# A change to a kernel

A Trainium2 kernel in raw Bass for eight cores. Each change is traced through the code before it is run; then its result is given, and at the end why.

## The inputs

From the reference program:

~~~python
kernel_name = 'mk_sandwich_d1_jaxref_1024_1348f0'
def setup_inputs(seed: int = 0):
    np.random.seed(seed)
    _w = jnp.asarray
    def _L0_attn_setup():
        import jax, jax.numpy as jnp
        import numpy as np
        H = 16
        D = 64
        W = 256
        def _sliding_window_attn(q, k, v, S):
            B = q.shape[0]
            C = S // W
            qc = q.reshape(B, H, C, W, D)
            def window(x):
                xp = jnp.pad(x, ((0, 0), (0, 0), (W, W), (0, 0)))
                xr = xp.reshape(B, H, C + 2, W, D)
                return jnp.concatenate([xr[:, :, i:i + C] for i in range(3)], axis=3)
            kc, vc = (window(k), window(v))
            i = jnp.arange(W)[:, None]
            j = jnp.arange(3 * W)[None, :]
            band = jnp.abs(j - W - i) <= W
            kpos = jnp.arange(C)[:, None, None] * W + (j - W)[None]
            valid = band[None] & (kpos >= 0) & (kpos < S)
            scores = jnp.einsum('bhcqd,bhckd->bhcqk', qc, kc)
            scores = jnp.where(valid[None, None], scores, -jnp.inf)
            probs = jax.nn.softmax(scores, axis=-1)
            out = jnp.einsum('bhcqk,bhckd->bhcqd', probs, vc)
            return out.reshape(B, H, S, D)
        key = jax.random.key(seed)
        ks = jax.random.split(key, 7)
        B, S, E = (2, 4096, 1024)
        init = lambda k, shape: jax.random.normal(k, shape, jnp.float32) * 0.02
        return {'hidden_states': jax.random.normal(ks[0], (B, S, E), jnp.float32), 'Wq': init(ks[1], (E, E)), 'bq': init(ks[2], (E,)), 'Wk': init(ks[3], (E, E)), 'bk': init(ks[4], (E,)), 'Wv': init(ks[5], (E, E)), 'bv': init(ks[6], (E,))}
    _L0_attn_in = _L0_attn_setup()
    def _L0_ffn_setup():
        import jax, jax.numpy as jnp
        import numpy as np
        HIDDEN = 1024
        INTER = 4096
        key = jax.random.key(seed)
        k1, k2, k3, k4, k5 = jax.random.split(key, 5)
        hidden_states = jax.random.normal(k1, (4, 2048, HIDDEN), dtype=jnp.float32)
        W1 = jax.random.normal(k2, (HIDDEN, INTER), dtype=jnp.float32) * (1.0 / np.sqrt(HIDDEN))
        b1 = jax.random.normal(k3, (INTER,), dtype=jnp.float32) * 0.02
        W2 = jax.random.normal(k4, (INTER, HIDDEN), dtype=jnp.float32) * (1.0 / np.sqrt(INTER))
        b2 = jax.random.normal(k5, (HIDDEN,), dtype=jnp.float32) * 0.02
        return {'hidden_states': hidden_states, 'W1': W1, 'b1': b1, 'W2': W2, 'b2': b2}
    _L0_ffn_in = _L0_ffn_setup()
    _d = {
        "L0_attn_hidden_states": _L0_attn_in["hidden_states"],
        "L0_attn_Wq": _L0_attn_in["Wq"],
        "L0_attn_bq": _L0_attn_in["bq"],
        "L0_attn_Wk": _L0_attn_in["Wk"],
        "L0_attn_bk": _L0_attn_in["bk"],
        "L0_attn_Wv": _L0_attn_in["Wv"],
        "L0_attn_bv": _L0_attn_in["bv"],
        "L0_ffn_W1": _L0_ffn_in["W1"],
        "L0_ffn_b1": _L0_ffn_in["b1"],
        "L0_ffn_W2": _L0_ffn_in["W2"],
        "L0_ffn_b2": _L0_ffn_in["b2"],
    }
    _x0 = _d["L0_attn_hidden_states"]
    _d["L0_attn_hidden_states"] = jax.random.normal(jax.random.fold_in(jax.random.key(seed), 1), (4, 8192, 1024), dtype=_x0.dtype)
    del _x0
    return _d
~~~

## The kernel

This version passes the check below. Parts that the changes do not touch are left out, as marked.

~~~python
import numpy as np
import ml_dtypes
import concourse.bass as bass
import concourse.mybir as mybir
from concourse.bass_utils import run_bass_kernel_spmd
F32 = mybir.dt.float32
BF16 = mybir.dt.bfloat16
AX = mybir.AxisListType.X
ALU = mybir.AluOpType
ACT = mybir.ActivationFunctionType
E = 1024
H = 16
D = 64
SEQ = 8192
TOK = 4096
HT = TOK + 256
FIRST = 2
NKT = FIRST + HT // 128
NGRP = NKT // 4
NQUAD = TOK // 512
NU = NQUAD * 8
RING = 8
VRING = 12
VW = H * 65
EPS = 1e-5
INTER = 4096
NST = TOK // 512
ARENA = 16512
PAIR_OF = {3: 0, 4: 1, 2: 2, 7: 2, 0: 3, 5: 3, 1: 4, 6: 4}
PAIR_TILES = {0: (3,), 1: (4,), 2: (2, 7), 3: (0, 5), 4: (1, 6)}
MASKED = {0: (384, 512, 0), 1: (0, 128, 128), 2: (256, 512, 0), 3: (0, 256, 0), 4: (128, 384, 0)}
def q_range(t):
    return max(0, t - 4), min(3, t)
def first_key(g, i):
    return max(i, FIRST - 4 * g)
def q_tiles(g):
    return [q for q in range(4 * g - 2, 4 * g + 2) if 0 <= q < 4 * NQUAD]
def ring_runs(tile, n):
    out = []
    done = 0
    while done < n:
        slot = (tile + done) % RING
        run = min(n - done, RING - slot)
        out.append((done * 128, slot * 128, run * 128))
        done += run
    return out
def tiles_of(g):
    return range(max(FIRST, 4 * g), 4 * g + 4)
def halves(name):
    return [("pj", name, 0), ("pj", name, 1)]
def kq(g, c):
    return halves(("k", g, c)) + (halves(("q", g, c)) if q_tiles(g) else [])
def vee(g, half):
    return [p for t in tiles_of(g) for p in halves(("v", t, half))]
BATCHES = [(2, 2), (4, 2), (6, 2)] + [(4 * g, 4) for g in range(2, NGRP)]
BATCH_OF = {t: n for n, (t0, m) in enumerate(BATCHES) for t in range(t0, t0 + m)}
def norm(n):
    t0, m = BATCHES[n]
    tiles = range(t0, t0 + m)
    return ([(kind, t) for t in tiles for kind in ("l0", "l1")] + [("rs", n), ("nm", n)] +
            [(kind, t) for t in tiles for kind in ("ap", "tr")])
def turned(n):
    t0, m = BATCHES[n]
    return [("pt", t, half) for t in range(t0, t0 + m) for half in range(2)]
def prelude():
    return (norm(0) + turned(0) + norm(1) + kq(0, 0) + kq(0, 1) + turned(1) + norm(2) +
            kq(0, 2) + turned(2) + kq(1, 0) + kq(1, 1))
PREP = ("a0", "a1", "am", "ax", "b0", "b1", "bn", "st")
def slot_order():
    first, last = -7, 5 * (NU - 1) + 11
    extra = {s: [] for s in range(first, last)}
    def spread(parts, s0, s1):
        for i, part in enumerate(parts):
            extra[s0 + i * (s1 - s0) // len(parts)].append(part)
    spread(kq(1, 2) + vee(0, 0) + kq(0, 3) + kq(1, 3) + vee(1, 0), -7, 6)
    late = vee(0, 1) + vee(1, 1)
    parts = []
    for c in range(4, 8):
        parts += kq(0, c) + kq(1, c) + late[len(late) * (c - 4) // 8 * 2:len(late) * (c - 3) // 8 * 2]
    spread(parts, 6, 25)
    spread(vee(2, 0) + vee(2, 1), 26, 43)
    for i in range(4):
        extra[-6 + i] += [("l0", 8 + i), ("l1", 8 + i)]
        extra[2 * i].append(("ap", 8 + i))
        extra[3 + 2 * i].append(("tr", 8 + i))
    extra[-2] += [("rs", BATCH_OF[8]), ("nm", BATCH_OF[8])]
    for w in range(NQUAD):
        s0 = 40 * w
        for c in range(8):
            if w > 0:
                k0, k1, q0, q1 = kq(w + 1, c)
                for i, part in enumerate((k0, k1, q0, q1)):
                    extra[s0 + 5 * c - 14 + i].append(part)
        g = w + 2
        if w > 0 and g < NGRP:
            parts = vee(g, 0) + vee(g, 1)
            for i in range(8):
                extra[s0 + 5 + 5 * i].append(parts[2 * i])
                extra[s0 + 6 + 5 * i].insert(0, parts[2 * i + 1])
            lead = 10 if w > 1 else 0
            for i in range(4):
                t = 4 * g + i
                extra[s0 - lead - 26 + 5 * i].append(("l0", t))
                extra[s0 - lead - 25 + 5 * i].append(("l1", t))
                extra[s0 - lead - 9 + 2 * i].append(("ap", t))
                extra[s0 - lead - 7 + 2 * i].append(("tr", t))
            extra[s0 - lead - 10] += [("rs", BATCH_OF[4 * g]), ("nm", BATCH_OF[4 * g])]
    for k in range(4):
        s0 = 245 + 14 * k
        extra[s0 - 2].append(("ld", 0, k))
        for i, step in enumerate(PREP):
            extra[s0 + 4 + (3 * i + 1) // 2].append((step, 0, k))
    for i in range(16):
        extra[50 + 11 * i].append(("cast", i % 2 + 1, i // 2))
    for s, piece in ((270, 6), (273, 7), (288, 4), (290, 5), (292, 0), (294, 2), (308, 1), (309, 3)):
        extra[s].append(("w1", piece))
    for s, piece in ((303, 0), (304, 2), (322, 1), (322, 3)):
        extra[s].append(("w2l", piece))
    spread([p for ci in H_EARLY for p in halves(("h", 0, ci))], 305, last)
    order = []
    for s in range(first, last):
        u, p = divmod(s + 7, 5)
        if u < NU:
            order.append(("S", u, p))
        u, p = divmod(s, 5)
        if 0 <= u < NU:
            order.append(("T", u, p))
        u, r = divmod(s - 7, 5)
        if 0 <= u < NU and r < 4:
            order += [("PV", u, 2 * r), ("PV", u, 2 * r + 1)]
        if s % 5 == 3 and (s + 2) // 5 < NU:
            order.append(("mT", (s + 2) // 5))
        order += extra[s]
    return order
H_EARLY = [24, 25, 26, 27, 28, 29, 30, 31, 16, 17, 18, 19]
H_FIRST = H_EARLY + [20, 21, 22, 23] + [4 * k + i for k in (0, 2, 1, 3) for i in range(4)]
W2_FIRST = [4 * k + i for k in (0, 2, 1, 3, 4, 5, 6, 7) for i in range(4)]
def ffn_order():
    order = []
    for s in range(NST):
        if s > 0:
            order.append(("f1", s - 1, 3))
        for i, ci in enumerate(H_FIRST if s == 0 else range(32)):
            if i >= len(H_EARLY) or s > 0:
                order.append(("h", s, ci))
            if s > 0 and i == 1:
                order.append(("f2", s - 1, 3))
            step_of, m = (i - len(H_EARLY), 5) if s == 0 else (i, 8)
            if s + 1 < NST and step_of >= 0:
                k, r = divmod(step_of, m)
                if r == 0:
                    order.append(("ld", s + 1, k))
                if r == m // 2:
                    order += [(step, s + 1, k) for step in PREP[:4]]
                if r == m - 1:
                    order += [(step, s + 1, k) for step in PREP[4:]]
        if s + 1 < NST:
            order.append(("xt", s + 1))
        for tt in range(4):
            order.append(("w2", s, tt))
            if tt < 3 or s + 1 == NST:
                order += [("f1", s, tt), ("f2", s, tt)]
    return order
def build_program():
    nc = bass.Bass("TRN2", target_bir_lowering=False)
    x_d = nc.dram_tensor("x", [HT, E], F32, kind="ExternalInput")
    wk_d = nc.dram_tensor("wk", [8, 128, E], F32, kind="ExternalInput")
    wq_d = nc.dram_tensor("wq", [8, 128, E], F32, kind="ExternalInput")
    wv_d = nc.dram_tensor("wv", [2, 128, 4096], F32, kind="ExternalInput")
    w1_d = nc.dram_tensor("w1", [8, 128, 4096], F32, kind="ExternalInput")
    w2_d = nc.dram_tensor("w2", [8, 128, 4096], F32, kind="ExternalInput")
    bq_d = nc.dram_tensor("bq", [128, 8], F32, kind="ExternalInput")
    bk_d = nc.dram_tensor("bk", [128, 8], F32, kind="ExternalInput")
    b1_d = nc.dram_tensor("b1", [128, 32], F32, kind="ExternalInput")
    bv_d = nc.dram_tensor("bv", [128, E], F32, kind="ExternalInput")
    b2_d = nc.dram_tensor("b2", [128, E], F32, kind="ExternalInput")
    masks_d = nc.dram_tensor("masks", [128, 512], BF16, kind="ExternalInput")
    ident_d = nc.dram_tensor("ident", [128, 128], BF16, kind="ExternalInput")
    o_d = nc.dram_tensor("o", [TOK, E], F32, kind="ExternalOutput")
    ctx_d = nc.dram_tensor("ctx", [TOK, E], F32, kind="Internal")
    x2_d = nc.dram_tensor("x2", [TOK, E], F32, kind="Internal")
    w1b_d = nc.dram_tensor("w1b", [8, 128, 4096], BF16, kind="Internal")
    w2b_d = nc.dram_tensor("w2b", [8, 128, 4096], BF16, kind="Internal")
    top = ARENA
    def place(name, shape, dtype, at=None):
        nonlocal top
        size = shape[1] * (4 if dtype == F32 else 2)
        if at is None:
            at = top
            top += (size + 31) // 32 * 32
        return nc.alloc_sbuf_tensor_at(name, shape, dtype, offset=at)
    ident = place("ident_sb", [128, 128], BF16)
    ones = place("ones_sb", [128, 128], BF16)
    masks = place("masks_sb", [128, 512], BF16)
    bk = place("bk_sb", [128, 8], F32)
    bq = place("bq_sb", [128, 8], F32)
    bqs = place("bqs_sb", [128, 8], F32)
    b1 = place("b1_sb", [128, 32], F32)
    b2 = place("b2_sb", [128, E], F32)
    eps = place("eps_sb", [128, 1], F32)
    st = place("st_sb", [128, 48], F32)
    mv = place("mv_sb", [128, 8], F32)
    lv = place("lv_sb", [128, 4], F32)
    rs = place("rs_sb", [128, 4], F32)
    nm = place("nm_sb", [128, 4], F32)
    neg = place("neg_sb", [128, 48], F32)
    rl = place("rl_sb", [128, 8], F32)
    pst = place("pst_sb", [128, 36], F32)
    pmv = place("pmv_sb", [128, 6], F32)
    plv = place("plv_sb", [128, 3], F32)
    prs = place("prs_sb", [128, 3], F32)
    pnm = place("pnm_sb", [128, 3], F32)
    nma = place("nma_sb", [128, 32], F32)
    fnm = place("fnm_sb", [128, 2], F32)
    r1 = top
    r2 = r1 + 65536
    rh = r2 + 49152
    r3 = rh + 16384
    r4 = r3 + 32768
    r5 = r4 + 28672
    assert r5 + 12288 <= nc.sbuf_usable_end
    wk = place("wk_sb", [128, 8192], BF16, r1)
    wq = place("wq_sb", [128, 8192], BF16, r1 + 16384)
    wv = place("wv_sb", [128, 8192], BF16, r1 + 32768)
    xnT = [place(f"xnT_sb{i}", [128, 4096], BF16, at) for i, at in enumerate((r1 + 49152, r1 + 57344, rh))]
    kT = place("kT_sb", [128, 8 * RING * 128], BF16, r2)
    qT = place("qT_sb", [128, 8 * RING * 128], BF16, r2 + 16384)
    pT = [place("pT_sb0", [128, 5120], BF16, r2 + 32768), place("pT_sb1", [128, 5120], BF16, r5)]
    cx = [place(f"cx_sb{i}", [128, 512], F32, r2 + 43008 + 2048 * i) for i in range(3)]
    xe = [place(f"xe_sb{i}", [128, E], F32, r2 + 32768 + 4096 * i) for i in range(4)]
    v_sb = place("v_sb", [128, VRING * VW], BF16, r3)
    bv = place("bv_sb", [128, E], F32, r3 + 24960)
    mT = [place(f"mT_sb{i}", [128, 512], BF16, r3 + 29056 + 1024 * i) for i in range(2)]
    x_sb = [place(f"x_sb{i}", [128, E], F32, r4 + 4096 * i) for i in range(4)]
    xn = [place(f"xn_sb{i}", [128, E], BF16, r4 + 16384 + 2048 * i) for i in range(4)]
    mh = [place(f"mh_sb{i}", [128, 512], BF16, r5 + 10240 + 1024 * i) for i in range(2)]
    w1 = place("w1_sb", [128, 32768], BF16, r1)
    w2a = place("w2a_sb", [128, 24576], BF16, r2)
    w2b = place("w2b_sb", [128, 8192], BF16, r3 + 16384)
    ha = place("ha_sb", [128, 8192], BF16, rh)
    hb = place("hb_sb", [128, 8192], BF16, r3)
    x2 = [place(f"x2_sb{i}", [128, E], F32, r4 + 4096 * i) for i in range(2)]
    cl = place("cl_sb", [128, E], F32, r4 + 8192)
    xn2 = [place(f"xn2_sb{i}", [128, E], BF16, r4 + 12288 + 2048 * i) for i in range(4)]
    x2T = place("x2T_sb", [128, 4096], BF16, r4 + 20480)
    f_sb = [place(f"f_sb{i}", [128, E], F32, r5 + 4096 * i) for i in range(2)]
    xo = place("xo_sb", [128, E], F32, r5 + 8192)
    def x_of(t):
        return xe[t - 4] if 4 <= t < 8 else x_sb[t % 4]
    def h_of(ci):
        return hb[:, ci * 512:ci * 512 + 512] if ci < 16 else ha[:, (ci - 16) * 512:(ci - 15) * 512]
    def w2_of(ic):
        return w2a[:, ic * 1024:ic * 1024 + 1024] if ic < 24 else w2b[:, (ic - 24) * 1024:(ic - 23) * 1024]
    ps = nc.alloc_psum_tensor("ps", [128, 4096], F32)
    ps_S = ps[:, 0:1024]
    ps_T = ps[:, 1024:2048]
    ps_V = [ps[:, 2048 + 512 * i:2048 + 512 * i + 260] for i in range(2)]
    ps_J = [ps[:, 3072 + 512 * i:3584 + 512 * i] for i in range(2)]
    ps_h = [ps[:, 512 * i:512 * (i + 1)] for i in range(4)]
    ps_f = [ps[:, 2048 + 1024 * i:3072 + 1024 * i] for i in range(2)]
    sem = nc.alloc_semaphore
    s_const = sem("const_loaded")
    s_wk = [sem(f"wk_loaded{c}") for c in range(8)]
    s_wq = [sem(f"wq_loaded{c}") for c in range(8)]
    s_wv = [sem(f"wv_loaded{c}") for c in range(2)]
    s_set = sem("constants_set")
    s_x = [sem(f"x_loaded{i}") for i in range(4)]
    s_xe = [sem(f"x_early_loaded{i}") for i in range(4)]
# ... lines 269 to 323 left out
    pre = prelude()
    order = pre + slot_order()
    forder = ffn_order()
    use, filled, emptied = {}, {}, {}
    n_a = n_v = 0
    for it in order:
        name = it[1] if it[0] == "pj" else it if it[0] == "mT" else None
        if name is None:
            continue
        if name not in use:
            use[name] = len(use)
        if it[0] == "mT" or it[2] == 1:
            filled[name] = len(filled) + 1
            if name[0] == "v":
# ... lines 338 to 348 left out
    h_user = {n: name for name, n in h_no.items()}
    h_last = {s: max(n for it, n in h_no.items() if it[1] == s) + 1 for s in range(NST)}
    def pair_no(u, p):
        return 5 * u + p + 1
    def prep_no(s, k):
        return 4 * s + k
    def turned_x(g):
        return [(s_ta, 4 * g + 2), (s_tv, 4 * g + 2)] if g < 2 else [
            (s_xt[g % 3][i], 16 * (g // 3 + g % 3 // 2)) for i in range(4)]
    def turn_view(t, half):
        g, i = divmod(t, 4)
        return xnT[g][:].rearrange("p (c t) -> p c t", c=8)[:, 4 * half:4 * half + 4, 128 * i:128 * i + 128]
    def turn_bank(t, half):
        n = t % 2 * 2 + half
        return ps[:, 512 * n:512 * n + 512]
    def x_loaded(t):
        if 4 <= t < 8:
            return s_xe[t - 4], 16
        return s_x[t % 4], 16 * max(1, t // 4 - (1 if t % 4 < FIRST else 0))
    def tensor_program(pe):
        pe.wait_ge(s_const, 16 * 5)
        pe.wait_ge(s_set, 5)
        for it in order:
            kind = it[0]
            if kind == "S":
# ... lines 374 to 485 left out
                                       wv[:, hv * 4096 + e8 * 512:hv * 4096 + e8 * 512 + 512],
                                       start=(e8 == 0), stop=(e8 == 7))
                    else:
                        w = wk if name[0] == "k" else wq
                        c = name[2]
                        qts = q_tiles(g)
                        a = (qts[0] - 4 * g + 2) * 128 if name[0] == "q" else (tiles_of(g)[0] - 4 * g) * 128
                        m = 128 * len(qts if name[0] == "q" else tiles_of(g))
                        mm = pe.matmul(out[:, 0:m], w[:, c * 1024 + e8 * 128:c * 1024 + e8 * 128 + 128],
                                       xnT[g % 3][:, e8 * 512 + a:e8 * 512 + a + m],
                                       start=(e8 == 0), stop=(e8 == 7))
                    if e8 == 0 and n >= 2:
                        mm._wait_ge(*emptied[user[n - 2]])
                if half == 1:
                    mm.then_inc(s_pj, 1)
        pe.wait_ge(s_ex, 5 * NU)
        pe.wait_ge(s_mx, 5 * NU)
        for it in forder:
            kind, s = it[0], it[1]
            if kind == "h":
                ci = it[2]
                n = h_no[it]
                if s == 0 and ci % 4 == 0:
                    pe.wait_ge(s_w1[ci // 4], 16)
                if s > 0 and ci == 0:
                    pe.wait_ge(s_x2t, 64 * (s + 1))
                for e8 in range(8):
                    mm = pe.matmul(ps_h[n % 4], w1[:, ci * 1024 + e8 * 128:ci * 1024 + e8 * 128 + 128],
                                   x2T[:, e8 * 512:e8 * 512 + 512], start=(e8 == 0), stop=(e8 == 7))
                    if e8 == 0 and n >= 4:
                        mm._wait_ge(*h_done[h_user[n - 4]])
                mm.then_inc(s_h, 1)
            elif kind == "w2":
                tt = it[2]
                n = 4 * s + tt
                if n == 0:
                    pe.wait_ge(s_cx, 2 * NU)
                if n == 1:
                    pe.wait_ge(s_ja, n_a)
                    pe.wait_ge(s_jv, n_v)
                if n >= 2:
                    pe.wait_ge(s_f0, n - 1)
                ics = W2_FIRST if s == 0 else range(32)
                for i, ic in enumerate(ics):
                    if n == 0 and i % 4 == 0:
                        pe.wait_ge(s_w2[ic // 4], 16)
                    for eh in range(2):
                        mm = pe.matmul(ps_f[n % 2][:, 512 * eh:512 * eh + 512],
                                       h_of(ic)[:, tt * 128:tt * 128 + 128],
                                       w2_of(ic)[:, eh * 512:eh * 512 + 512],
                                       start=(i == 0), stop=(i == 31))
                        if tt == 0 and eh == 0:
                            mm._wait_ge(*h_done[("h", s, ic)])
                mm.then_inc(s_w, 1)
    def vector_program(v):
        v.memset(ones[:], 1.0).then_inc(s_set, 1)
        v.memset(eps[:], EPS).then_inc(s_set, 1)
        v.memset(mh[0][:], 0.0).then_inc(s_set, 1)
        v.memset(mh[1][:], 0.0).then_inc(s_set, 1)
        v.memset(v_sb[:].rearrange("p (s d) -> p s d", d=65)[:, :, 64:65], 1.0).then_inc(s_set, 1)
        def prepare(it):
            kind, s, k = it
            n = prep_no(s, k)
            xt = x2[n % 2]
            if kind == "a0":
                v.bn_stats(pst[:, 0:6], cl[:, 0:512])._wait_ge(s_cl, 16 * (n + 1)).then_inc(s_p1, 1)
            elif kind == "a1":
                v.bn_stats(pst[:, 6:12], cl[:, 512:1024])._wait_ge(s_cl, 16 * (n + 1)).then_inc(s_p1, 1)
                v.bn_aggr(pmv[:, 0:2], pst[:, 0:12])._wait_ge(s_p1, 4 * n + 2).then_inc(s_p2, 1)
            elif kind == "am":
                v.scalar_tensor_tensor(nma[:, n:n + 1], pmv[:, 0:1], -1.0, prs[:, 0:1],
                                       op0=ALU.mult, op1=ALU.mult)._wait_ge(s_p4, 2 * n + 1).then_inc(s_p5, 1)
            elif kind == "ax":
                v.wait_ge(s_x2[n % 2], 16 * (n // 2 + 1))
                v.scalar_tensor_tensor(xt[:], cl[:], prs[:, 0:1], xt[:],
                                       op0=ALU.mult, op1=ALU.add)._wait_ge(s_p4, 2 * n + 1).then_inc(s_xa, 1)
            elif kind == "b0":
                v.bn_stats(pst[:, 12:18], xt[:, 0:512])._wait_ge(s_xa, n + 1).then_inc(s_p1, 1)
            elif kind == "b1":
                v.bn_stats(pst[:, 18:24], xt[:, 512:1024])._wait_ge(s_xa, n + 1).then_inc(s_p1, 1)
                v.bn_aggr(pmv[:, 2:4], pst[:, 12:24])._wait_ge(s_p1, 4 * n + 4).then_inc(s_p2, 1)
            elif kind == "bn":
                v.scalar_tensor_tensor(pnm[:, 1:2], pmv[:, 2:3], -1.0, prs[:, 1:2],
                                       op0=ALU.mult, op1=ALU.mult)._wait_ge(s_p4, 2 * n + 2).then_inc(s_p5, 1)
        for it in order:
            kind = it[0]
            if kind == "l0":
                t = it[1]
                i = t % 4
                if t >= 6:
                    v.wait_ge(s_mv, t - 5)
                v.bn_stats(st[:, 12 * i:12 * i + 6], x_of(t)[:, 0:512])._wait_ge(*x_loaded(t)).then_inc(s_ln, 1)
            elif kind == "l1":
                t = it[1]
                i = t % 4
                v.bn_stats(st[:, 12 * i + 6:12 * i + 12], x_of(t)[:, 512:1024])._wait_ge(*x_loaded(t)).then_inc(s_ln, 1)
                if t >= 6:
                    v.wait_ge(s_ap, t - 5)
                v.bn_aggr(mv[:, 2 * i:2 * i + 2], st[:, 12 * i:12 * i + 12])._wait_ge(
                    s_ln, 2 * t - 2).then_inc(s_mv, 1)
            elif kind == "nm":
                n = it[1]
                t0, m = BATCHES[n]
                i = t0 % 4
                v.scalar_tensor_tensor(nm[:, i:i + m], mv[:].rearrange("p (i two) -> p i two", two=2)[:, i:i + m, 0],
                                       -1.0, rs[:, i:i + m], op0=ALU.mult, op1=ALU.mult)._wait_ge(
                    s_rs, n + 1).then_inc(s_nm, 1)
                if n == 1:
                    v.tensor_scalar_mul(bqs[:], bq[:], 0.125)._wait_ge(s_const, 16 * 5).then_inc(s_set, 1)
            elif kind == "pt" and it[2] == 1:
                t = it[1]
                v.tensor_copy(turn_view(t, 1), turn_bank(t, 1).rearrange("p (c t) -> p c t", c=4))._wait_ge(
                    s_pt, 2 * t - 2).then_inc(s_tv, 1)
            elif kind == "S":
                u, p = it[1], it[2]
                g = u // 8
                nb = neg[:, 24 * (u % 2):24 * (u % 2) + 24]
                if p < 4:
                    n = 128 * (4 - first_key(g, p) + p)
                    v.reduce_max(nb[:, 2 * p:2 * p + 2], ps_S.rearrange("p (h k) -> p h k", h=2)[:, :, 0:n],
                                 axis=AX, negate=True)._wait_ge(s_S, pair_no(u, p)).then_inc(s_mx, 1)
                else:
                    v.reduce_max(nb[:, 8:16].rearrange("p (q h) -> p h q", h=2),
                                 ps_S.rearrange("p (h q k) -> p h q k", h=2, q=4),
                                 axis=AX, negate=True)._wait_ge(s_S, pair_no(u, p)).then_inc(s_mx, 1)
                    v.tensor_tensor(nb[:, 16:24], nb[:, 0:8], nb[:, 8:16], op=ALU.min)._wait_ge(
                        s_mx, pair_no(u, p)).then_inc(s_neg, 1)
                    view = mh[u % 2][:].rearrange("p (q h c) -> p q h c", q=4, h=2)
                    both = nb[:, 16:24].rearrange("p (q h) -> p q h", h=2)
                    v.tensor_copy(view[:, :, :, 0], both)._wait_ge(s_neg, u + 1).then_inc(s_mh, 1)
                    v.scalar_tensor_tensor(view[:, :, :, 1], both, 1.0, view[:, :, :, 0], op0=ALU.mult,
                                           op1=ALU.subtract)._wait_ge(s_mh, 2 * u + 1).then_inc(s_mh, 1)
            elif kind == "PV" and it[2] % 4 == 3:
                u, hd = it[1], it[2] // 4
                n = 2 * u + hd
                pv = ps_V[hd].rearrange("p (q d) -> p q d", d=65)
                r4_ = rl[:, 4 * hd:4 * hd + 4]
                if n >= 2:
                    v.wait_ge(s_cx, n - 1)
                v.reciprocal(r4_, pv[:, :, 64])._wait_ge(s_PV, 8 * u + 4 * hd + 4).then_inc(s_rl, 1)
                if hd == 0 and u >= 3:
                    v.wait_ge(s_cd[u % 3], 16 * (u // 3))
                v.tensor_tensor(cx[u % 3][:].rearrange("p (q d) -> p q d", d=128)[:, :, 64 * hd:64 * hd + 64],
                                pv[:, :, 0:64], r4_.unsqueeze(2).to_broadcast([128, 4, 64]),
                                op=ALU.mult)._wait_ge(s_rl, n + 1).then_inc(s_cx, 1)
            elif kind == "pj" and it[2] == 1 and it[1][0] == "v":
                name = it[1]
                t, hv = name[1], name[2]
                if t == FIRST and hv == 0:
                    v.wait_ge(s_bv, 16)
                slot = v_sb[:, t % VRING * VW:t % VRING * VW + VW]
                v.tensor_tensor(slot[:, 520 * hv:520 * hv + 520].rearrange("p (h d) -> p h d", d=65)[:, :, 0:64],
                                ps_J[use[name] % 2].rearrange("p (h d) -> p h d", d=64),
                                bv[:, 512 * hv:512 * hv + 512].rearrange("p (h d) -> p h d", d=64),
                                op=ALU.add)._wait_ge(s_pj, filled[name]).then_inc(s_jv, 1)
            elif kind in PREP:
                prepare(it)
        v.wait_ge(s_PV, 8 * NU)
        v.wait_ge(s_b2, 16)
        for it in forder:
            kind, s = it[0], it[1]
            if kind in PREP:
                prepare(it)
            elif kind == "h" and h_no[it] % 2:
                ci = it[2]
                n = h_no[it]
                v.tensor_scalar(h_of(ci), ps_h[n % 4], b1[:, ci:ci + 1], 0.0,
                                op0=ALU.add, op1=ALU.max)._wait_ge(s_h, n + 1).then_inc(s_hv, 1)
            elif kind == "f1":
                n = 4 * s + it[2]
                f = f_sb[n % 2]
                if n >= 2:
                    v.wait_ge(s_out[n % 2], 16 * (n // 2))
                v.tensor_tensor(f[:], ps_f[n % 2], b2[:], op=ALU.add)._wait_ge(s_w, n + 1).then_inc(s_f0, 1)
                v.bn_stats(pst[:, 24:30], f[:, 0:512])._wait_ge(s_f0, n + 1).then_inc(s_f1, 1)
                v.bn_stats(pst[:, 30:36], f[:, 512:1024]).then_inc(s_f1, 1)
                v.bn_aggr(pmv[:, 4:6], pst[:, 24:36])._wait_ge(s_f1, 2 * n + 2).then_inc(s_f2, 1)
            elif kind == "f2":
                n = 4 * s + it[2]
                f = f_sb[n % 2]
                v.scalar_tensor_tensor(pnm[:, 2:3], pmv[:, 4:5], -1.0, prs[:, 2:3],
                                       op0=ALU.mult, op1=ALU.mult)._wait_ge(s_f4, n + 1).then_inc(s_f5, 1)
                v.tensor_tensor(fnm[:, n % 2:n % 2 + 1], pnm[:, 2:3], nma[:, n:n + 1], op=ALU.add)._wait_ge(
                    s_f5, 2 * n + 1).then_inc(s_f5, 1)
                v.scalar_tensor_tensor(f[:], f[:], prs[:, 2:3], xo[:], op0=ALU.mult, op1=ALU.add)._wait_ge(
                    s_xo, 16 * (n + 1)).then_inc(s_f6, 1)
    def scalar_program(a):
        a.wait_ge(s_set, 2)
        def prepare(it):
            kind, s, k = it
            n = prep_no(s, k)
            if kind in ("a1", "b1"):
                i = 0 if kind == "a1" else 1
                m = 2 * n + i
                a.activation(plv[:, i:i + 1], pmv[:, 2 * i + 1:2 * i + 2], ACT.Ln, bias=eps[:, 0:1])._wait_ge(
                    s_p2, m + 1).then_inc(s_p3, 1)
                a.activation(prs[:, i:i + 1], plv[:, i:i + 1], ACT.Exp, scale=-0.5)._wait_ge(
                    s_p3, m + 1).then_inc(s_p4, 1)
            elif kind == "bn":
                if s > 1:
                    a.wait_ge(s_x2t, 64 * s)
                a.activation(xn2[k][:], x2[n % 2][:], ACT.Identity, bias=pnm[:, 1:2], scale=prs[:, 1:2])._wait_ge(
                    s_p5, 2 * n + 2).then_inc(s_xb, 1)
        for it in order:
            kind = it[0]
            if kind == "rs":
                n = it[1]
                t0, m = BATCHES[n]
                i = t0 % 4
                a.activation(lv[:, i:i + m], mv[:].rearrange("p (i two) -> p i two", two=2)[:, i:i + m, 1], ACT.Ln,
                             bias=eps[:, 0:1])._wait_ge(s_mv, t0 + m - 2).then_inc(s_lv, 1)
                a.activation(rs[:, i:i + m], lv[:, i:i + m], ACT.Exp, scale=-0.5)._wait_ge(
                    s_lv, n + 1).then_inc(s_rs, 1)
            elif kind == "ap":
                t = it[1]
                i = t % 4
                if 6 <= t < 12:
                    a.wait_ge(s_pt, 2 * (t - 4) - 2)
                elif t >= 12:
                    a.wait_ge(*turned_x(t // 4 - 1)[i])
                a.activation(xn[i][:], x_of(t)[:], ACT.Identity, bias=nm[:, i:i + 1], scale=rs[:, i:i + 1])._wait_ge(
                    s_nm, BATCH_OF[t] + 1).then_inc(s_ap, 1)
            elif kind == "pt" and it[2] == 0:
                t = it[1]
                a.copy(turn_view(t, 0), turn_bank(t, 0).rearrange("p (c t) -> p c t", c=4))._wait_ge(
                    s_pt, 2 * t - 3).then_inc(s_ta, 1)
            elif kind == "mT":
                u = it[1]
                a.copy(mT[u % 2][:], ps_J[use[it] % 2])._wait_ge(s_pj, filled[it]).then_inc(s_ja, 1)
            elif kind == "T":
                u, p = it[1], it[2]
                if p == 0 and u >= 2:
                    a.wait_ge(s_PV, 8 * (u - 1))
                a.activation(pT[u % 2][:, 1024 * p:1024 * p + 1024], ps_T, ACT.Exp)._wait_ge(
                    s_T, pair_no(u, p)).then_inc(s_ex, 1)
            elif kind == "pj" and it[2] == 1 and it[1][0] in ("k", "q"):
                name = it[1]
                g, c = name[1], name[2]
                out = ps_J[use[name] % 2]
                if name == ("k", 0, 0):
                    a.wait_ge(s_const, 16 * 5)
                    a.wait_ge(s_set, 6)
                if name[0] == "k":
                    t0, m = tiles_of(g)[0], 128 * len(tiles_of(g))
                    ks = (c * RING + t0 % RING) * 128
                    a.activation(kT[:, ks:ks + m], out[:, 0:m], ACT.Identity, bias=bk[:, c:c + 1])._wait_ge(
                        s_pj, filled[name]).then_inc(s_ja, 1)
                else:
                    qts = q_tiles(g)
                    a.wait_ge(s_pj, filled[name])
                    runs = ring_runs(qts[0], len(qts))
                    for col, qs, m in runs:
                        ev = a.activation(qT[:, c * RING * 128 + qs:c * RING * 128 + qs + m], out[:, col:col + m],
                                          ACT.Identity, bias=bqs[:, c:c + 1], scale=0.125)
                    ev.then_inc(s_ja, 1)
            elif kind == "pj" and it[2] == 1 and it[1][0] == "h":
                name = it[1]
                ci = name[2]
                a.activation(h_of(ci), ps_J[use[name] % 2], ACT.Relu, bias=b1[:, ci:ci + 1])._wait_ge(
                    s_pj, filled[name]).then_inc(s_ja, 1)
            elif kind in PREP:
                prepare(it)
        a.wait_ge(s_PV, 8 * NU)
        for it in forder:
            kind, s = it[0], it[1]
            if kind in PREP:
                prepare(it)
            elif kind == "h" and h_no[it] % 2 == 0:
                ci = it[2]
                n = h_no[it]
                a.activation(h_of(ci), ps_h[n % 4], ACT.Relu, bias=b1[:, ci:ci + 1])._wait_ge(
                    s_h, n + 1).then_inc(s_ha, 1)
            elif kind == "f2":
                n = 4 * s + it[2]
                a.activation(plv[:, 2:3], pmv[:, 5:6], ACT.Ln, bias=eps[:, 0:1])._wait_ge(s_f2, n + 1).then_inc(s_f3, 1)
                a.activation(prs[:, 2:3], plv[:, 2:3], ACT.Exp, scale=-0.5)._wait_ge(s_f3, n + 1).then_inc(s_f4, 1)
                a.wait_ge(s_f5, 2 * n + 2)
                a.activation(f_sb[n % 2][:], f_sb[n % 2][:], ACT.Identity, bias=fnm[:, n % 2:n % 2 + 1])._wait_ge(
                    s_f6, n + 1).then_inc(s_f7, 1)
    def pool_program(g):
        def load_kq(c):
            g.dma_start(wk[:, 1024 * c:1024 * c + 1024], wk_d[c, :, :]).then_inc(s_wk[c], 16)
            g.dma_start(wq[:, 1024 * c:1024 * c + 1024], wq_d[c, :, :]).then_inc(s_wq[c], 16)
        def load_v(c):
            g.dma_start(wv[:, 4096 * c:4096 * c + 4096], wv_d[c, :, :]).then_inc(s_wv[c], 16)
        load_kq(0)
        for i in range(2, 4):
            g.wait_ge(s_x[i], 16)
        load_kq(1)
        load_kq(2)
        for i in range(4):
            g.wait_ge(s_xe[i], 16)
        load_v(0)
        load_kq(3)
        load_kq(4)
        load_v(1)
        for c in range(5, 8):
            load_kq(c)
        g.wait_ge(s_const, 16 * 5)
        w1_free = [("k", 8, 3), ("k", 8, 7), ("q", 8, 3), ("q", 8, 7), ("v", NKT - 1, 0), ("v", NKT - 1, 1),
                   ("q", 6, 7), ("q", 7, 7)]
        w2_free = {0: 59, 2: 59, 1: 63, 3: 63}
        for it in order:
            if it[0] == "T":
                u, p = it[1], it[2]
                a, b, m = MASKED[p]
                part = pT[u % 2][:, 1024 * p:1024 * p + 1024].rearrange("p (h q) -> p h q", h=2)[:, :, a:b]
                mask = masks[:].rearrange("p (h q) -> p h q", h=2)[:, :, m:m + b - a]
                g.tensor_tensor(part, part, mask, op=ALU.mult)._wait_ge(s_ex, pair_no(u, p)).then_inc(s_mk, 1)
            elif it[0] == "cast":
                k = it[2]
                src, dst, done = (w1_d, w1b_d, s_c1) if it[1] == 1 else (w2_d, w2b_d, s_c2)
                g.dma_start(dst[k, :, :], src[k, :, :]).then_inc(done[k], 16)
            elif it[0] == "w1":
                k = it[1]
                g.wait_ge(s_c1[k], 16)
                g.wait_ge(s_pj, filled[w1_free[k]])
                g.dma_start(w1[:, 4096 * k:4096 * k + 4096], w1b_d[k, :, :]).then_inc(s_w1[k], 16)
            elif it[0] == "w2l":
                k = it[1]
                g.wait_ge(s_c2[k], 16)
                g.wait_ge(s_T, pair_no(w2_free[k], 4))
                g.dma_start(w2a[:, 4096 * k:4096 * k + 4096], w2b_d[k, :, :]).then_inc(s_w2[k], 16)
        for k in range(4, 8):
            g.wait_ge(s_c2[k], 16)
        g.wait_ge(s_PV, 8 * NU)
        g.dma_start(w2a[:, 16384:20480], w2b_d[4, :, :]).then_inc(s_w2[4], 16)
        g.dma_start(w2b[:, 0:4096], w2b_d[6, :, :]).then_inc(s_w2[6], 16)
        g.dma_start(w2b[:, 4096:8192], w2b_d[7, :, :]).then_inc(s_w2[7], 16)
        for i in range(3):
            g.wait_ge(s_cd[i], 16 * ((NU - 1 - i) // 3 + 1))
        g.dma_start(w2a[:, 20480:24576], w2b_d[5, :, :]).then_inc(s_w2[5], 16)
    def sync_program(sp):
        def load_x(t):
            sp.dma_start(x_of(t)[:], x_d[128 * (t - FIRST):128 * (t - FIRST) + 128, :]).then_inc(x_loaded(t)[0], 16)
        for t in range(FIRST, 4):
            load_x(t)
        for dst, src in ((bk, bk_d), (bq, bq_d), (ident, ident_d), (masks, masks_d), (b1, b1_d)):
            sp.dma_start(dst[:], src[:, :]).then_inc(s_const, 16)
        for t in range(4, 10):
            load_x(t)
        def load(s, k):
            n = prep_no(s, k)
            if n == 0:
                sp.wait_ge(s_ap, NKT - FIRST)
                for g in range(NGRP - 3, NGRP):
                    for need in turned_x(g):
                        sp.wait_ge(*need)
# ... lines 834 to 843 left out
        def save(s, k):
            n = prep_no(s, k)
            sp.dma_start(x2_d[128 * n:128 * n + 128, :], x2[n % 2][:])._wait_ge(s_xa, n + 1).then_inc(s_xs[n % 2], 16)
        def turn(s, k):
            n = prep_no(s, k)
            sp.dma_start_transpose(x2T[:].rearrange("p (c t) -> p c t", c=8)[:, :, 128 * k:128 * k + 128],
                                   xn2[k][:])._wait_ge(s_xb, n + 1).then_inc(s_x2t, 16)
        for it in order:
            kind = it[0]
            if kind == "tr":
# ... lines 854 to 870 left out
            elif kind == "PV" and it[2] == 7:
                u = it[1]
                g, j = divmod(u, 8)
                sp.dma_start(ctx_d[512 * g:512 * g + 512, 128 * j:128 * j + 128].rearrange("(q p) c -> p q c", p=128),
                             cx[u % 3][:].rearrange("p (q c) -> p q c", q=4))._wait_ge(
                    s_cx, 2 * u + 2).then_inc(s_cd[u % 3], 16)
            elif kind == "ld":
                load(it[1], it[2])
            elif kind == "st":
                save(it[1], it[2])
                turn(it[1], it[2])
        for it in forder:
            kind, s = it[0], it[1]
            if kind == "ld":
                load(s, it[2])
            elif kind == "st":
# ... lines 887 to 904 left out
        for i in range(2):
            sp.wait_ge(s_out[i], 16 * 2 * NST)
    with nc.Block() as block:
        block.sync(sync_program)
# ... lines 909 to 913 left out
_NC_CACHE = {}
def _get_nc():
    if "nc" not in _NC_CACHE:
        _NC_CACHE["nc"] = build_program()
    return _NC_CACHE["nc"]
def _blocks(w, n_out):
    rows, cols = w.shape
    return np.ascontiguousarray(
        w.reshape(rows // 128, 128, cols // n_out, n_out).transpose(2, 1, 0, 3).reshape(cols // n_out, 128, -1))
def kernel(L0_attn_hidden_states, L0_attn_Wq, L0_attn_bq, L0_attn_Wk, L0_attn_bk,
# ... lines 924 to 941 left out
    for c in range(8):
        b, h = c // 2, c % 2
        xs = np.ascontiguousarray(x[b, :HT] if h == 0 else x[b, SEQ - HT:][::-1])
        in_maps.append({
            "x": xs, "wq": wq_l, "wk": wk_l, "wv": wv_l, "w1": w1_l, "w2": w2_l,
            "bq": bq_l, "bk": bk_l, "bv": bv_l, "b1": b1_l, "b2": b2_l,
            "masks": masks, "ident": ident,
        })
# ... lines 950 to 958 left out
~~~

## The check

Each version is built for the chip and then run in the instruction-level simulator with its race detector on. The run must end, and the outputs must be finite and agree with the reference within bounds. A version can fail by a data race, a semaphore race, a deadlock, NaN or inf, wrong values, a read of memory that it has not written, or a refusal by the build. The simulator fills memory that was never written with NaN and refuses most reads of bytes that still belong to an earlier tile. The race detector takes semaphore waits and drains, with what follows from them, as order. Queue order serves between TensorE's matmuls and transposes, except in the row-tile case below; on another engine it does not order a compute instruction's write after an earlier compute instruction's read, whatever the distance. It also counts as data races, when nothing orders them, two engines on one PSUM bank and 32-partition quadrant, reads included; two matmuls from different row tiles of one tiling mode into one bank and quadrant; and two Pool instructions in which different Q7 cores both read or both write the same 16 partitions, the cores being counted from each operand's start partition. A wait on an engine's compute instruction covers its earlier compute instructions. Most reads of SBUF or PSUM bytes last written under another tensor's name are refused, padding included.

## Change 1, to the kernel above

~~~diff
--- before.py
+++ after.py
@@ -112,6 +112,7 @@
             extra[s0 + 4 + (3 * i + 1) // 2].append((step, 0, k))
     for i in range(16):
         extra[50 + 11 * i].append(("cast", i % 2 + 1, i // 2))
+    extra[311].append(("ld", 1, 0))
     for s, piece in ((270, 6), (273, 7), (288, 4), (290, 5), (292, 0), (294, 2), (308, 1), (309, 3)):
         extra[s].append(("w1", piece))
     for s, piece in ((303, 0), (304, 2), (322, 1), (322, 3)):
@@ -128,9 +129,9 @@
         u, r = divmod(s - 7, 5)
         if 0 <= u < NU and r < 4:
             order += [("PV", u, 2 * r), ("PV", u, 2 * r + 1)]
+        order += extra[s]
         if s % 5 == 3 and (s + 2) // 5 < NU:
             order.append(("mT", (s + 2) // 5))
-        order += extra[s]
     return order
 H_EARLY = [24, 25, 26, 27, 28, 29, 30, 31, 16, 17, 18, 19]
 H_FIRST = H_EARLY + [20, 21, 22, 23] + [4 * k + i for k in (0, 2, 1, 3) for i in range(4)]
@@ -148,10 +149,10 @@
             step_of, m = (i - len(H_EARLY), 5) if s == 0 else (i, 8)
             if s + 1 < NST and step_of >= 0:
                 k, r = divmod(step_of, m)
-                if r == 0:
-                    order.append(("ld", s + 1, k))
                 if r == m // 2:
                     order += [(step, s + 1, k) for step in PREP[:4]]
+                    if k < 3 or s + 2 < NST:
+                        order.append(("ld", s + 1 + (k + 1) // 4, (k + 1) % 4))
                 if r == m - 1:
                     order += [(step, s + 1, k) for step in PREP[4:]]
         if s + 1 < NST:
@@ -590,8 +591,6 @@
                 v.scalar_tensor_tensor(nm[:, i:i + m], mv[:].rearrange("p (i two) -> p i two", two=2)[:, i:i + m, 0],
                                        -1.0, rs[:, i:i + m], op0=ALU.mult, op1=ALU.mult)._wait_ge(
                     s_rs, n + 1).then_inc(s_nm, 1)
-                if n == 1:
-                    v.tensor_scalar_mul(bqs[:], bq[:], 0.125)._wait_ge(s_const, 16 * 5).then_inc(s_set, 1)
             elif kind == "pt" and it[2] == 1:
                 t = it[1]
                 v.tensor_copy(turn_view(t, 1), turn_bank(t, 1).rearrange("p (c t) -> p c t", c=4))._wait_ge(
@@ -723,7 +722,8 @@
                 g, c = name[1], name[2]
                 out = ps_J[use[name] % 2]
                 if name == ("k", 0, 0):
-                    a.wait_ge(s_const, 16 * 5)
+                    a.activation(bqs[:], bq[:], ACT.Copy, scale=0.125)._wait_ge(s_const, 16 * 5).then_inc(s_set, 1)
+                if name == ("q", 0, 0):
                     a.wait_ge(s_set, 6)
                 if name[0] == "k":
                     t0, m = tiles_of(g)[0], 128 * len(tiles_of(g))
~~~

### Trace

1. The hunks in order:
   - `slot_order` adds `("ld", 1, 0)` at slot 311 (`cl`, `x2[0]`).
   - `order += extra[s]` moves ahead of the `mT` append, which alters the order of uses of the two `ps_J` banks.
   - `ffn_order` issues its loads earlier, right after `PREP[:4]`.
   - The VectorE `bqs` multiply is removed.
   - ScalarE writes `bqs` with `ACT.Copy` at `("k", 0, 0)`, and the `s_set` wait for 6 moves to `("q", 0, 0)`.

2. Slot 311: for k=3, `s0 = 287`, and `st` is at 291 + 22//2 = 302. So `ld(1,0)`, n=4, follows `st(0,3)`. It reads ctx rows 512 to 639, written by u=8..15, whose last `PV` is near slot 85. `load` is partly left out, so its own waits cannot be seen.

3. `ffn_order`: for s=0, k=0..2 emit ld(1,1), ld(1,2), ld(1,3), and k=3 emits ld(2,0). At s=6, k=3, `s + 2 < NST` is 8 < 8, so nothing is emitted. Each tile loads once, in rising n. Load n+1 now precedes `save(n)`, whose wait is `s_xa >= n+1`. Does `cl` still have a guard against `ax` of n? That depends on the left-out lines of `load`, so it stays open. `x2[(n+1)%2]` was saved by n-1, whose `st` is still earlier.

4. `bqs`: can the ScalarE increment of `s_set` stand in for a memset in PE's `wait_ge(s_set, 5)`? `prelude` puts `norm(0)` and `turned(0)` before `kq(0, 0)`. ScalarE's `pt` copies wait on `s_pt`, raised by PE after its wait for 5. The sixth increment therefore follows that wait, and the wait for 6 at `("q", 0, 0)` covers ScalarE's own write. `bk` is covered by the preceding instruction's wait on `s_const`; the Trainium skill gives ScalarE a strict FIFO queue.

5. VectorE loses its `s_const` wait. Its `b1` reads come after `v.wait_ge(s_PV, 8 * NU)`, and PE began with `s_const` at 80, so that order is kept transitively.

6. The `mT` move. `use[name]` numbers each name at its first appearance (half 0, or `mT`), and the bank is `use % 2`. A projection issues its first matmul with `mm._wait_ge(*emptied[user[n - 2]])`, and increments `s_pj` only at half 1. Two names may be open at once; can a third now start?

7. First trips: slots -7 to 24 carry one sequential projection stream, so at most one name is open when `mT` arrives. A late trip, w=2: `kq` lands at slots 1, 2, 3, 4 mod 5, and `vee` at 0 with its half 1 inserted first at 1. At slot 3 mod 5 the order is q0, `mT`, and then q1 at 4. Two names are open, one per bank, which is sound.

8. Slots 26 to 41 carry two streams. `spread(vee(2, 0) + vee(2, 1), 26, 43)` has 16 parts, and i*17//16 = i, so there is one part per slot 26..41: half 0 on even slots, half 1 on odd ones. For w=1, `s0 + 5 * c - 14 + i` starts at 26 and appends after them: k0 at 26, k1 at 27, q0 at 28, q1 at 29.

9. Slot 28 has 28 % 5 == 3, so `mT(6)` is there.
   - Before the change: slot 27 closes v(8) and k(2,0), then come `mT`, v(9) half 0 and q(2,0) half 0. With `mT` as use n, v(9) is n+1 and q is n+2, on `mT`'s bank, which empties without any later PE work.
   - After the change: v(9,0) half 0 takes use n, q(2,0) half 0 takes n+1, then `mT(6)` takes n+2, on v(9,0)'s bank. Half 1 of v(9,0) comes only at slot 29.

10. `mT` as use n+2 needs the bank emptied of use n. VectorE empties v(9,0) after `s_pj >= filled[name]`, an increment attached to half 1, which sits behind `mT` in PE's program. The PE lines for `mT` are left out. A wait on `emptied[user[n - 2]]` there can never be met. The bank reuse needs such a wait, because ScalarE and VectorE drain the banks asynchronously. MATMULs start in program order by the Trainium skill's TensorE page, so nothing later on PE can pass the blocked one.

11. Ranking: the cycle at slot 28 does not depend on timing: PE waits for VectorE, which waits for a later PE matmul. It precedes slot 311 and the FFN loads, so the open question on `cl` comes second. Were the unseen `mT` wait absent, the bank of an open accumulation would be overwritten instead. The forecast is a hang.

Verdict before the run: it deadlocks (chance of passing: 4 in 100).

### Result

The version deadlocked.

~~~text
DeadlockException: Deadlock detected!
simulate(): machine quiescent with 21 timeline(s) still parked — deadlock:
  core 0 I-147: parked on SemWait { wait: SyncWait { sync_type: semaphore, id: 163, ant_name: Some("ctx_scaled"), wait_mode: sem_ge_imm, wait_value: Some(10), wait_reg: None }, receive_overhead_ns: 0 }
  core 0 I-14984: parked on SemWait { wait: SyncWait { sync_type: semaphore, id: 154, ant_name: Some("scores_filled"), wait_mode: sem_ge_imm, wait_value: Some(37), wait_reg: None }, receive_overhead_ns: 7 }
  core 0 I-16843: parked on SemWait { wait: SyncWait { sync_type: semaphore, id: 151, ant_name: Some("pj_filled"), wait_mode: sem_ge_imm, wait_value: Some(54), wait_reg: None }, receive_overhead_ns: 8 }
  core 0 I-2205: parked on SemWait { wait: SyncWait { sync_type: semaphore, id: 153, ant_name: Some("pj_emptied_by_vector"), wait_mode: sem_ge_imm, wait_value: Some(14), wait_reg: None }, receive_overhead_ns: 12 }
  core 0 I-707: parked on SemWait { wait: SyncWait { sync_type: semaphore, id: 159, ant_name: Some("exp_done"), wait_mode: sem_ge_imm, wait_value: Some(30), wait_reg: None }, receive_overhead_ns: 35 }
[cut]
~~~

## Trying a fix

Steps 9 and 10 found it. PE's `pj_emptied_by_vector` wait for 14 is v(9,0), the fourteenth v use. `pj_filled` 54, which nothing raises, is `mT(6)`, while `scores_filled` 37, `S(7, 1)`, is slot 29. The moved `order += extra[s]` must follow `mT` again.

~~~diff
--- before.py
+++ after.py
@@ -130,7 +130,7 @@
         if 0 <= u < NU and r < 4:
             order += [("PV", u, 2 * r), ("PV", u, 2 * r + 1)]
-        order += extra[s]
         if s % 5 == 3 and (s + 2) // 5 < NU:
             order.append(("mT", (s + 2) // 5))
+        order += extra[s]
     return order
 H_EARLY = [24, 25, 26, 27, 28, 29, 30, 31, 16, 17, 18, 19]
~~~

`mT(6)` again takes its bank before v(9,0) opens, and every later slot returns to the passing order. The early loads and the ScalarE `bqs` stay. In the passing kernel `ld(0, k)` already stood before `st(0, k - 1)`, at slots 243 + 14k and 246 + 14k, so `load` likely guards `cl` itself. The remaining risk is a wait in its left-out lines or the new `bqs` instruction, and it looks small. Chance of passing: 89 in 100.

The patched version passed the check.

The patched version ends and agrees with the reference, though it was not run on a chip. The patch cures the cycle and gives up one part of the change, the extras ahead of `mT`; spacing the halves from `spread(vee(2, 0) + vee(2, 1), 26, 43)` was another place to mend. "Every later slot" is not exact: 311 keeps `("ld", 1, 0)`. The `cl` guard was a guess at left-out lines; the pass bears it out within the check.

## Why change 1 failed

The rule, from the code, is that use n+2 of a `ps_J` bank waits for use n to be emptied. So a name may not stay open, its half 1 still ahead in PE's program, when the second use after it starts. In the first kernel `mT` stood before the extras of its slot, and its bank empties without later PE work. A chip would hang too: by the Trainium skill's TensorE page, MATMULs start in program order.

The trace in hindsight. The forecast was right, and by the real cause. Steps 8 to 10 decided it, and they hold. Step 10 rested on the left-out PE lines for `mT` and assumed their wait; the parked wait on `pj_emptied_by_vector` confirms it. Step 3 left open whether `cl` is guarded against the earlier load, because `load` is partly left out. The failing run stops at slot 28 and never gets that far. The patched version keeps those load changes and passes, which settles the doubt for the check.

To carry over. When a change reorders users of a two-bank PSUM rotation on an in-order engine, list the uses open at each point. A third use started before the first one's closing matmul waits for work behind itself.
